# A change to a kernel

A Trainium2 kernel in Tile. Each change is traced through the code before it is run; then its result is given, and at the end why.

## The inputs

The reference program's inputs, by name, type and shape:

~~~text
L0_attn_x: float32 [4, 1024, 128]
L0_attn_time_decay: float32 [1, 1, 128]
L0_attn_time_first: float32 [1, 1, 128]
L0_attn_time_mix_k: float32 [1, 1, 128]
L0_attn_time_mix_v: float32 [1, 1, 128]
L0_attn_time_mix_r: float32 [1, 1, 128]
L0_attn_Wk: float32 [128, 128]
L0_attn_Wv: float32 [128, 128]
L0_attn_Wr: float32 [128, 128]
L0_attn_Wo: float32 [128, 128]
L0_ffn_w_gate: int32 [384, 128]
L0_ffn_w_up: int32 [384, 128]
L0_ffn_w_down: int32 [128, 384]
L1_attn_Wq: float32 [128, 128]
L1_attn_bq: float32 [128]
L1_attn_Wk: float32 [128, 128]
L1_attn_bk: float32 [128]
L1_attn_Wv: float32 [128, 128]
L1_attn_bv: float32 [128]
L1_attn_Wo: float32 [128, 128]
L1_attn_bo: float32 [128]
L1_ffn_ln_gamma: float32 [128]
L1_ffn_ln_beta: float32 [128]
L1_ffn_abel_w: float32 [128, 128]
L1_ffn_abel_b: float32 [128]
L1_ffn_moe_gate_w: float32 [128, 8]
L1_ffn_moe_gate_b: float32 [8]
L1_ffn_ew1: float32 [8, 128, 256]
L1_ffn_eb1: float32 [8, 256]
L1_ffn_ew2: float32 [8, 256, 128]
L1_ffn_eb2: float32 [8, 128]
L1_ffn_gens: float32 [3, 128, 128]
L1_ffn_gc_w: float32 [256, 1]
L1_ffn_gc_b: float32 [1]
~~~

## The kernel

This version passes the check below. Parts that the changes do not touch are left out, as marked.

~~~python
from contextlib import ExitStack
import numpy as np
import concourse.bacc as bacc
import concourse.bass as bass
import concourse.tile as tile
from concourse import mybir
from concourse._compat import with_exitstack
from concourse.bass_utils import run_bass_kernel_spmd
F32 = mybir.dt.float32
F32R = mybir.dt.float32r
BF16 = mybir.dt.bfloat16
I32 = mybir.dt.int32
U32 = mybir.dt.uint32
AF = mybir.ActivationFunctionType
ALU = mybir.AluOpType
AX = mybir.AxisListType
PSUM = bass.MemoryType.PSUM
P = 128
B, T, D = 4, 1024, 128
NT = T // P
HID = 384
NHB = HID // P
H, DH = 16, 8
E, EH = 8, 256
NROT = 3
NS = 2 * T // P + E - 1
NE = D + 2
WB = EH + 2 * NE + 2
WBT = WB + NE // 2
NSQ = 19
LN_EPS = 1e-5
FEPS = 1e-6
NEG = -1e38
CH = 512
NC = T // CH
TC = CH // P
MW = TC * NE
MB = 8
OFFSETS = (0.0, 20.0, 40.0, 60.0, 5.0)
_C = {}
def _const_pack():
    cols = []
    pos = 0
    def add(name, a):
        nonlocal pos
        a = np.asarray(a, np.float32).reshape(P, -1)
        _C[name] = (pos, a.shape[1])
        pos += a.shape[1]
        cols.append(a)
# ... lines 50 to 55 left out
    add("smask", ((p[:, None] % 32) // DH) == (np.arange(32)[None, :] // DH))
    normal = np.arange(NT)[None, :] * P + p[:, None] + 1.0
    add("normal", normal)
    add("inormal", np.float32(1.0) / normal.astype(np.float32))
    add("ekey", np.broadcast_to(E - np.arange(E), (P, E)))
    add("mhalf", np.full((P, NT), -0.5))
    add("stri", p[:, None] < p[None, :])
    add("cap", np.broadcast_to(128.0 * np.arange(E), (P, E)))
    add("tidx", np.broadcast_to(np.arange(NS), (P, NS)))
    return np.concatenate(cols, axis=1)
_CONST = _const_pack()
@with_exitstack
def body(ctx, tc, ap, out):
    nc = tc.nc
    V, S, G, PE = nc.vector, nc.scalar, nc.gpsimd, nc.tensor
    cp = ctx.enter_context(tc.tile_pool(name="cp", bufs=1))
    wp = ctx.enter_context(tc.tile_pool(name="wp", bufs=1))
    sp = ctx.enter_context(tc.tile_pool(name="sp", bufs=2))
    ps = ctx.enter_context(tc.tile_pool(name="ps", bufs=2, space=PSUM))
    dp = ctx.enter_context(tc.tile_pool(name="dp", bufs=1, space=bass.MemoryType.DRAM))
    SPE = [mybir.EngineType.SP]
    def sb(shape, dt, tag, bufs=None):
        return sp.tile(shape, dt, tag=tag, name=nm(tag), bufs=bufs)
    cnt = [0]
    def nm(s):
        cnt[0] += 1
        return f"{s}_{cnt[0]}"
    cur = [0]
    def mid(n, dt=F32):
        if cur[0] == B:
            return sp.tile([P, MW], dt, tag="mx", name=nm(n), bufs=8)
        return sp.tile([P, MW], dt, tag=f"m{cur[0]}", name=nm(n), bufs=MB)
    def pst(tag):
        q = cur[0] % B
        return ps.tile([P, 512], F32, tag=f"q{q}", name=nm(tag), bufs=2)
    cst = cp.tile([P, _CONST.shape[1]], F32, name="cst")
    x = cp.tile([P, B, NT, D], F32, name="x")
    xin = ap["x"].rearrange("b (t p) d -> p b t d", p=P)
    nc.sync.dma_start(x[:, 0], xin[:, 0])
    nc.scalar.dma_start(cst, ap["cst"])
    def C(name):
        o, n = _C[name]
        return cst[:, o:o + n]
    ident = C("ident")
    def load(name, shape, dt=F32, tag=None, eng=None):
        t = (wp if tag is None else sp).tile(shape, dt, tag=tag or nm("w"), name=nm(name))
        (eng or nc.sync).dma_start(t, ap[name])
        return t
    def split(src, shape, name):
        hi = wp.tile(shape, F32R, name=nm(name + "h"))
        lo = wp.tile(shape, F32R, name=nm(name + "l"))
        S.activation(hi, src, AF.Copy)
        V.tensor_tensor(lo, src, hi, ALU.subtract)
        return hi, lo
    def mm3(o, w, c0, c1, yh, yl, start=True, stop=True):
        wh, wl = w
        PE.matmul(o, wh[:, c0:c1], yh, start=start, stop=False)
        PE.matmul(o, wh[:, c0:c1], yl, start=False, stop=False)
        PE.matmul(o, wl[:, c0:c1], yh, start=False, stop=stop)
    def ffn0_weights():
        r = {}
        for n in ("w_gate", "w_up"):
            wi = mid("wi", I32)[:, :HID]
            nc.sync.dma_start(wi, ap[n])
            wf = mid("wf")[:, :HID]
            V.tensor_copy(wf, wi)
            r[n] = split(wf, [P, HID], n)
        wi = mid("wi", I32)[:, :HID].rearrange("p (i d) -> p i d", d=D)
        nc.sync.dma_start(wi, ap["w_down"])
        wd = wp.tile([P, NHB, D], F32, name="wd")
        V.tensor_copy(wd, wi)
        r["w_down"] = wd
        return r
    fw = ffn0_weights()
    for b in range(1, B):
        nc.sync.dma_start(x[:, b], xin[:, b])
    def rwkv_weights():
        r = {}
        r["vec"] = vec = load("rvec", [P, 5])
        om = wp.tile([P, 3], F32, name="om")
        V.tensor_scalar(om, vec[:, 2:5], -1.0, 1.0, ALU.mult, ALU.add)
        wdec = wp.tile([P, 1], F32, name="wdec")
        S.activation(wdec, vec[:, 0:1], AF.Exp)
        V.tensor_scalar(wdec, wdec, -1.0, None, ALU.mult)
        r["w"] = wdec
        r["u"] = vec[:, 1:2]
        for i, n in enumerate(("rWk", "rWv", "rWr")):
            wt = load(n, [P, D], tag="rw")
            m1 = sb([P, D], F32, "rwm")
            V.tensor_scalar(m1, wt, vec[:, 2 + i:3 + i], None, ALU.mult)
            m2 = sb([P, D], F32, "rwm")
            V.tensor_scalar(m2, wt, om[:, i:i + 1], None, ALU.mult)
            r[n] = (split(m1, [P, D], n), split(m2, [P, D], n + "p"))
        r["rWo"] = load("rWo", [P, D])
        return r
    def bias_rows(dst, full, n):
        V.memset(dst, 0.0)
        res = full
        for i in range(3):
            piece = sb([P, n], BF16, "brp")
            V.tensor_copy(piece, res)
            q = 32 * i
            V.tensor_copy(dst[q:q + 1, :], piece[q:q + 1, :])
            if i < 2:
                nxt = sb([P, n], F32, "brr")
                V.tensor_tensor(nxt, res, piece, ALU.subtract)
                res = nxt
    onesb = wp.tile([65, P], BF16, name="onesb")
    V.memset(onesb, 1.0)
    def flow_weights():
        r = {}
        for n in ("fWq", "fWk", "fWv"):
            wt = load(n, [P, D], tag="rw")
            r[n] = split(wt, [P, D], n)
        r["fWo"] = load("fWo", [P, D])
        r["bqk"] = load("fbqk", [P, 2])
        bv = wp.tile([P, D], F32, name="fbv")
        nc.sync.dma_start(bv, ap["fbv"].partition_broadcast(P))
        r["bv"] = bv
        bo = sb([P, D], F32, "fbo")
        nc.sync.dma_start(bo, ap["fbo"].partition_broadcast(P))
        r["bo"] = wp.tile([65, D], BF16, name="borow")
        bias_rows(r["bo"], bo, D)
        return r
    NA = D + E
    def expm_weights():
        A = mid("gens")[:, :NROT * D].rearrange("p (i d) -> p i d", d=D)
# ... lines 183 to 185 left out
        def tr(src):
            pt = pst("T")
            for i in range(NROT):
                PE.transpose(pt[:, i * D:(i + 1) * D], src[:, i, :], ident)
            dst = mid("xm_t")[:, :NROT * D].rearrange("p (i d) -> p i d", d=D)
            S.activation(dst, pt[:, :NROT * D].rearrange("p (i d) -> p i d", d=D), AF.Copy)
            return dst
        def mul(lt, r):
            pm = pst("C")
            for i in range(NROT):
                PE.matmul(pm[:, i * D:(i + 1) * D], lt[:, i, :], r[:, i, :], start=True, stop=True)
            return pm[:, :NROT * D].rearrange("p (i d) -> p i d", d=D)
        at = tr(a0)
        a2 = mid("xm_a2")[:, :NROT * D].rearrange("p (i d) -> p i d", d=D)
# ... lines 200 to 203 left out
        for i in range(1, 9):
            f.append(f[-1] / i)
        h = None
        for c0, c1 in ((6, 7), (4, 5), (2, 3)):
            nh = mid("xm_h")[:, :NROT * D].rearrange("p (i d) -> p i d", d=D)
            V.tensor_scalar(nh, idb, f[c0], None, ALU.mult)
            V.scalar_tensor_tensor(nh, a0, f[c1], nh, ALU.mult, ALU.add)
            if h is not None:
                V.tensor_tensor(nh, nh, mul(a2t, h), ALU.add)
            h = nh
            yield 2.0
        F = mid("xm_f")[:, :NROT * D].rearrange("p (i d) -> p i d", d=D)
        V.tensor_tensor(F, a0, mul(a2t, h), ALU.add)
        for _ in range(NSQ):
# ... lines 218 to 220 left out
            F = F2
            yield 2.2
        ft = tr(F)
        et = mid("xm_et")[:, :NROT * D].rearrange("p (i d) -> p i d", d=D)
        V.tensor_tensor(et, ft, idb, ALU.add)
        gcm = load("gcm", [P, 2])
        ra = sb([P, NE], F32, "xm_r", 2)
        V.memset(ra, 0.0)
        V.tensor_tensor(ra[:, :D], F[:, 2, :], ident, ALU.add)
        pm = pst("C")
        PE.matmul(pm[:, 0:1], et[:, 2, :], gcm[:, 1:2], start=True, stop=True)
        V.tensor_copy(ra[:, D:D + 1], pm[:, 0:1])
        for i in (1, 0):
            pm = pst("C")
            PE.matmul(pm[:, :NE], et[:, i, :], ra, start=True, stop=True)
            ra = sb([P, NE], F32, "xm_r", 2)
            V.tensor_copy(ra, pm[:, :NE])
        return ra
    def moe_weights():
        r = {}
        R = yield from expm_weights()
        gb = load("lgb", [P, 2])
        gamma, beta = gb[:, 0:1], gb[:, 1:2]
        ag = load("agw", [P, NA], tag="agw")
        agg = sb([P, NA], F32, "agg", 1)
        V.tensor_scalar(agg, ag, gamma, None, ALU.mult)
        r["ag"] = split(agg, [P, NA], "ag")
        bb = sb([P, P], F32, "bb", 1)
        V.tensor_copy(bb, beta.to_broadcast([P, P]))
        pm = pst("C")
        PE.matmul(pm[:, :NA], bb, ag, start=True, stop=True)
        agb = sb([P, NA], F32, "agb", 1)
        nc.sync.dma_start(agb, ap["agb"].partition_broadcast(P))
        V.tensor_tensor(agb, agb, pm[:, :NA], ALU.add)
        r["agb"] = wp.tile([65, NA], BF16, name="agrow")
        bias_rows(r["agb"], agb, NA)
        gca = wp.tile([P, D], F32, name="gca")
        nc.sync.dma_start(gca, ap["gca"].partition_broadcast(P))
        r["gca"] = gca
        gcb = wp.tile([P, 1], F32, name="gcb")
# ... lines 261 to 263 left out
        b1 = load("eb1", [P, E * 2], tag="eb1")
        blob = dp.tile([E, P, WBT], F32, name="blob")
        for e in range(E):
            w12 = mid("ew12")[:, :2 * EH].rearrange("p (e h) -> p e h", h=EH)
            nc.sync.dma_start(w12[:, 0], ap["ew1"][:, e, :])
            nc.sync.dma_start(w12[:, 1], ap["ew2"][:, e, :])
            wb = sb([P, WBT], F32, "wbt", 6)
            V.tensor_scalar(wb[:, :EH], w12[:, 0], gamma, None, ALU.mult)
            pw = pst("A")
            for k in range(2):
                PE.matmul(pw[:, k * NE:(k + 1) * NE], w12[:, 1, k * P:(k + 1) * P], R, start=True, stop=True)
                PE.matmul(pw[:, 2 * NE + k:2 * NE + k + 1], w12[:, 0, k * P:(k + 1) * P], beta, start=True, stop=True)
            S.activation(wb[:, EH:EH + 2 * NE], pw[:, :2 * NE], AF.Copy)
            V.tensor_tensor(wb[:, WB - 2:WB], b1[:, 2 * e:2 * e + 2], pw[:, 2 * NE:2 * NE + 2], ALU.add)
            nc.sync.dma_start(blob[e, :, :WB], wb[:, :WB])
            yield 1.5
        b2t = load("eb2", [P, E], tag="eb1")
        pm = pst("C")
        PE.matmul(pm[:E, :NE], b2t, R, start=True, stop=True)
        res = sb([E, NE], F32, "b2r", 2)
        V.tensor_copy(res, pm[:E, :NE])
        b2p = sb([E, 3, NE], BF16, "b2p", 1)
        for i in range(3):
            V.tensor_copy(b2p[:, i, :], res)
            if i < 2:
                nxt = sb([E, NE], F32, "b2r", 2)
                V.tensor_tensor(nxt, res, b2p[:, i, :], ALU.subtract)
                res = nxt
        nc.sync.dma_start(blob[:, 0:3, WB:], b2p.bitcast(F32))
        zt = sb([P, WBT - WB], F32, "zt", 1)
        V.memset(zt, 0.0)
        for e in range(E):
            nc.sync.dma_start(blob[e, 3:, WB:], zt[:P - 3, :])
        r["blob"] = blob
        r["zbuf"] = [dp.tile([NS * P, D], F32, name=f"zbuf{b}") for b in range(B)]
        r["obuf"] = [dp.tile([NS * P, NE], F32, name=f"obuf{b}") for b in range(B)]
        zz = sb([P, D], F32, "zz", 1)
        V.memset(zz, 0.0)
        for b in range(B):
            nc.sync.dma_start(r["zbuf"][b].rearrange("(n p) d -> p n d", p=P),
                              zz.unsqueeze(1).to_broadcast([P, NS, D]))
        r["stri"] = wp.tile([P, P], BF16, name="strib")
        V.tensor_copy(r["stri"], C("stri"))
        r["ones"] = wp.tile([P, P], BF16, name="onesbb")
        V.memset(r["ones"], 1.0)
        return r
    def stats(b, inner=False):
        st = sb([P, NT, 6], F32, "st", 4)
        for t in range(NT):
            V.bn_stats(st[:, t, :], x[:, b, t, :])
        s = sb([P, 8, NT], F32, "lns", 4)
        nmean, var, dl, rs = s[:, 0], s[:, 1], s[:, 2], s[:, 3]
        V.tensor_tensor(nmean, st[:, :, 1], st[:, :, 4], ALU.add)
        V.tensor_tensor(dl, st[:, :, 1], st[:, :, 4], ALU.subtract)
        V.tensor_scalar(nmean, nmean, -0.5, None, ALU.mult)
        V.tensor_tensor(var, st[:, :, 2], st[:, :, 5], ALU.add)
        V.tensor_tensor(dl, dl, dl, ALU.mult)
        V.tensor_scalar(dl, dl, 0.25, LN_EPS, ALU.mult, ALU.add)
        V.scalar_tensor_tensor(s[:, 4], var, 1.0 / D, dl, ALU.mult, ALU.add)
        G.tensor_tensor(rs, s[:, 4], C("mhalf"), ALU.pow)
        if not inner:
            return nmean, rs, None, None
        V.tensor_tensor(s[:, 5], rs, rs, ALU.mult)
        V.tensor_scalar(s[:, 6], s[:, 5], -LN_EPS, 1.0 + LN_EPS, ALU.mult, ALU.add)
        G.tensor_tensor(s[:, 7], s[:, 6], C("mhalf"), ALU.pow)
        V.tensor_tensor(s[:, 7], s[:, 7], rs, ALU.mult)
        sc = sb([P, 2, NT], F32, "lnx", 4)
        V.tensor_scalar(sc[:, 0], rs, 0.5, 1.0, ALU.mult, ALU.add)
        V.scalar_tensor_tensor(sc[:, 1], rs, 0.5, nmean, ALU.mult, ALU.mult)
        return nmean, s[:, 7], sc[:, 0], sc[:, 1]
    def tok(n):
        return mid(n)[:, :CH].rearrange("p (t d) -> p t d", d=D)
    def norm_T(b, c, nmean, rs, yh, yl, eng):
        y = tok("y")
        for i in range(TC):
            t = TC * c + i
            eng.tensor_scalar(y[:, i, :], x[:, b, t, :], nmean[:, t:t + 1], rs[:, t:t + 1], ALU.add, ALU.mult)
        pt = pst("T")
        for i in range(TC):
            PE.transpose(pt[:, i * P:(i + 1) * P], y[:, i, :], ident)
        S.activation(yh, pt, AF.Copy)
        V.tensor_tensor(yl, pt, yh, ALU.subtract)
        return y
    def xchunk(b, c):
        return x[:, b, TC * c:TC * c + TC, :].rearrange("p t d -> p (t d)")
    def ffn0(b):
        nmean, rs, _, _ = stats(b)
        yield 1.0
        for c in range(NC):
# ... lines 353 to 357 left out
            for hb in range(NHB):
# ... lines 359 to 364 left out
                V.tensor_tensor(sg, sg, pu, ALU.mult)
                hid.append(sg)
                yield 1.3
            pc = pst("C")
# ... lines 369 to 374 left out
            yield 2.6
    def rwkv(b):
        rw = need("rw")
        nmean, rs, _, _ = stats(b)
        yield 1.0
        w, u = rw["w"], rw["u"]
        cr = sb([P, 4], F32R, "rcr", 4)
        cf = sb([P, 3], F32, "rcf", 4)
        for c in range(NC):
            yh = mid("yh", F32R)[:, :CH + 2]
            yl = mid("yl", F32R)[:, :CH + 2]
            pp = mid("pp")[:, :CH + 1]
            aa = mid("raa")[:, :CH + 1]
            bb = mid("rbb")[:, :CH + 1]
            if c == 0:
                V.memset(yh[:, 0:2].bitcast(F32), 0.0)
                V.memset(yl[:, 0:2].bitcast(F32), 0.0)
                V.memset(pp[:, 0:1], NEG)
                V.memset(aa[:, 0:1], 0.0)
                V.memset(bb[:, 0:1], 0.0)
            else:
                V.tensor_copy(yh[:, 0:2], cr[:, 0:2])
                V.tensor_copy(yl[:, 0:2], cr[:, 2:4])
                for i, t in enumerate((pp, aa, bb)):
                    V.tensor_copy(t[:, 0:1], cf[:, i:i + 1])
            norm_T(b, c, nmean, rs, yh[:, 2:], yl[:, 2:], G)
            yield 0.5
# ... lines 402 to 438 left out
            den = mid("rden")[:, :CH]
            V.tensor_tensor(den, e1, bb[:, :CH], ALU.mult)
            V.tensor_tensor(den, den, e2, ALU.add)
            G.tensor_tensor(e2, e2, v, ALU.mult)
# ... lines 443 to 456 left out
            V.tensor_tensor(xs, xs, pc, ALU.add)
            yield 2.0
    def moe(b, ff):
        mw = need("mw")
        nmean, rs, xs_s, xs_t = stats(b, inner=True)
        yield 1.0
        g = sb([P, 10, NT], F32, "gsm", 4)
        m1, m2, w2, w1, gl, ga, gm, kmax = (g[:, i] for i in range(8))
        lg = sb([P, NT, E], F32, "lg")
        zs_, abs_ = [], []
        for c in range(NC):
            zh = mid("yh", F32R)[:, :CH]
            zl = mid("yl", F32R)[:, :CH]
            zs_.append(norm_T(b, c, nmean, rs, zh, zl, V))
            ab = tok("abel")
            abs_.append(ab)
            for t2 in range(TC // 2):
                pc = pst("C").rearrange("p (a n) -> p a n", a=2)
                t0 = TC * c + 2 * t2
                for i in range(2):
                    ts_ = slice((2 * t2 + i) * P, (2 * t2 + i + 1) * P)
                    o = pc[:, i, :NA]
                    PE.matmul(o, zh[:, ts_], mw["ag"][0], start=True, stop=False)
                    PE.matmul(o, zh[:, ts_], mw["ag"][1], start=False, stop=False)
                    PE.matmul(o, zl[:, ts_], mw["ag"][0], start=False, stop=False)
                    PE.matmul(o, onesb, mw["agb"], start=False, stop=True)
                V.tensor_copy(lg[:, t0:t0 + 2, :], pc[:, :, D:NA])
                S.activation(ab[:, 2 * t2:2 * t2 + 2, :], pc[:, :, :D], AF.Gelu)
                yield 0.8
        def bc(a):
            return a.unsqueeze(2).to_broadcast([P, NT, E])
        ek = C("ekey").unsqueeze(1).to_broadcast([P, NT, E])
        oh = sb([P, 2, NT, E], F32, "oh")
# ... lines 490 to 501 left out
        pc = pst("C")
        rk = pc[:, :NT * E].rearrange("p (t e) -> p t e", e=E)
        cn = pc[:, NT * E:NT * E + E]
        PE.matmul(rk, mw["stri"], oa, start=True, stop=False, skip_group_check=True)
        for t in range(NT - 1):
            PE.matmul(rk[:, t + 1:, :], mw["ones"], oa[:, t:t + 1, :].to_broadcast([P, NT - 1 - t, E]),
                      start=False, stop=t == NT - 2, skip_group_check=True)
        for t in range(NT):
            PE.matmul(cn, mw["ones"], oa[:, t, :], start=t == 0, stop=t == NT - 1, skip_group_check=True)
        cmp_ = sb([P, E, E], F32, "cmp")
        V.tensor_tensor(cmp_, cn.unsqueeze(2).to_broadcast([P, E, E]), C("cap").unsqueeze(1).to_broadcast([P, E, E]),
# ... lines 513 to 516 left out
        V.tensor_tensor(nt[:, 2], nt[:, 1], nt[:, 0], ALU.subtract)
        rks = sb([P, NT, E], F32, "rks")
        V.scalar_tensor_tensor(rks, nt[:, 2].unsqueeze(1).to_broadcast([P, NT, E]), float(P), rk, ALU.mult, ALU.add)
        sl = sb([P, 2, NT, E], F32, "sl")
        V.tensor_tensor(sl, oh, rks.unsqueeze(1).to_broadcast([P, 2, NT, E]), ALU.mult)
        slf = sb([P, 2, NT], F32, "slf")
        V.tensor_reduce(slf, sl, AX.X, ALU.add)
        sli = sb([P, 2, NT], I32, "sli", 4)
        V.tensor_copy(sli, slf)
        tc_ = sb([P, NS, E], F32, "tcmp")
        V.tensor_tensor(tc_, nt[:, 1].unsqueeze(1).to_broadcast([P, NS, E]),
                        C("tidx").unsqueeze(2).to_broadcast([P, NS, E]), ALU.is_le)
        tef = sb([P, NS], F32, "tef")
        V.tensor_reduce(tef, tc_, AX.X, ALU.add)
        te = sb([P, NS], I32, "te", 4)
        V.tensor_scalar(te, tef, float(E - 1), None, ALU.min)
        yield 1.5
        key = f"sc{ff}_{b}"
        zbuf, obuf = mw["zbuf"][b], mw["obuf"][b]
        for t in range(NT):
            for k in range(2):
                r = G.indirect_dma_start(out=zbuf[:, :],
                                         out_offset=bass.IndirectOffsetOnAxis(ap=sli[:, k, t:t + 1].bitcast(U32), axis=0),
                                         in_=zs_[t // TC][:, t % TC, :], in_offset=None)
                tc.declare_no_dep(r.ins, group=key, reason="the slots of different tokens differ")
                tc.add_to_no_dep_group(key, r.ins)
            if t % 2:
                yield 1.5
        V.tensor_tensor(w2, m2, m1, ALU.subtract)
        S.activation(w2, w2, AF.Tanh, scale=0.5)
        V.tensor_scalar(w1, w2, -0.5, 0.5, ALU.mult, ALU.add)
        V.tensor_scalar(w2, w2, 0.5, 0.5, ALU.mult, ALU.add)
        junk = sb([P, D], F32, "junk")
        for t in range(NT):
            V.scalar_tensor_tensor(junk, abs_[t // TC][:, t % TC, :], 1.0, mw["gca"], ALU.mult, ALU.mult,
                                   accum_out=gl[:, t:t + 1])
        yield 1.0
        zv = zbuf.rearrange("(n p) d -> p n d", p=P)
        ov = obuf.rearrange("(n p) d -> p n d", p=P)
        for n0 in range(0, NS, 4):
            nn = min(4, NS - n0)
            zs = tok("zs")
            nc.sync.dma_start(zs[:, :nn], zv[:, n0:n0 + nn, :])
# ... lines 560 to 563 left out
            V.tensor_copy(zT[:, :nn * P], pt[:, :nn * P])
            osb = mid("osb").rearrange("p (n d) -> p n d", d=NE)
            for i0 in range(0, nn, 2):
                pc = pst("C").rearrange("p (a n) -> p a n", a=2)
                n2 = min(2, nn - i0)
                for i in range(n2):
                    n = n0 + i0 + i
                    ev = nc.values_load(te[0:1, n:n + 1], engines=SPE, min_val=0, max_val=E - 1,
                                        skip_runtime_bounds_check_because="clamped to the last expert on the chip")
                    wb = sb([P, WBT], F32, "wbt", 6)
                    nc.sync.dma_start(wb, mw["blob"][bass.ds(ev, 1), :, :].rearrange("a p n -> (a p) n"))
                    pa = pst("AF"[n % 2])
                    hh = sb([P, 2, P], F32, "mh", 6)
                    for k in range(2):
                        PE.matmul(pa[:, k * P:(k + 1) * P], wb[:, k * P:(k + 1) * P],
                                  zT[:, (i0 + i) * P:(i0 + i + 1) * P], start=True, stop=True)
                        S.activation(hh[:, k], pa[:, k * P:(k + 1) * P], AF.Gelu, bias=wb[:, WB - 2 + k:WB - 1 + k])
                    for k in range(2):
                        PE.matmul(pc[:, i, :NE], hh[:, k], wb[:, EH + k * NE:EH + (k + 1) * NE], start=k == 0, stop=False)
                    PE.matmul(pc[:, i, :NE], mw["ones"][0:3, :], wb[0:3, WB:].bitcast(BF16), start=False, stop=True)
                    yield 1.1
                V.tensor_copy(osb[:, i0:i0 + n2, :], pc[:, :n2, :NE])
            nc.sync.dma_start(ov[:, n0:n0 + nn, :], osb[:, :nn])
        eo = {}
        for c in range(NC):
            for k in range(2):
                eo[k, c] = e_ = mid("eo").rearrange("p (t d) -> p t d", d=NE)
                for i in range(TC):
                    t = TC * c + i
                    G.indirect_dma_start(out=e_[:, i, :], out_offset=None, in_=obuf[:, :],
                                         in_offset=bass.IndirectOffsetOnAxis(ap=sli[:, k, t:t + 1].bitcast(U32), axis=0))
                yield 2.0
        for c in range(NC):
# ... lines 597 to 607 left out
                xt = x[:, b, t, :]
                S.activation(xt, xt, AF.Identity, scale=xs_s[:, t:t + 1], bias=xs_t[:, t:t + 1])
                V.scalar_tensor_tensor(xt, abs_[c][:, i, :], ga[:, t:t + 1], xt, ALU.mult, ALU.add)
                V.scalar_tensor_tensor(xt, eo[0, c][:, i, :D], w1[:, t:t + 1], xt, ALU.mult, ALU.add)
                V.scalar_tensor_tensor(xt, eo[1, c][:, i, :D], w2[:, t:t + 1], xt, ALU.mult, ALU.add)
            yield 2.0
    qexp = [cp.tile([P, 4, CH], F32, name=f"qexp{i}") for i in range(2)]
    for q_ in qexp:
        G.memset(q_, 0.0)
    qi = [0]
    def flow(b):
        aw = need("aw")
        nmean, rs, _, _ = stats(b)
        yield 1.0
        ones = C("ones")[:, 0:1].to_broadcast([P, CH])
        m32 = C("mask32").unsqueeze(1).to_broadcast([P, 16, 32])
        car = sb([P, 4], F32, "fcar", 4)
        cs_prev = st_prev = None
        def dots(a, c2):
            pc = pst("C")
            o = pc[:, :2 * TC * H].rearrange("p (s t h) -> p s t h", s=2, h=H)
            for s_, src in ((0, a), (1, c2)):
                for t in range(TC):
                    PE.matmul(o[:, s_, t, :], src[:, t * P:(t + 1) * P], C("heads"), start=True, stop=True)
            return o
        def widen(src):
            wd = mid("fwd")[:, :CH]
            S.activation(wd.rearrange("p (a d) -> p a d", d=DH),
                         src.rearrange("p t h -> p (t h)").unsqueeze(2).to_broadcast([P, TC * H, DH]), AF.Copy)
            pt = pst("T")
            for i in range(TC):
                PE.transpose(pt[:, i * P:(i + 1) * P], wd[:, i * P:(i + 1) * P], ident)
            return pt
        def scan(dst, src, j, c):
            V.tensor_tensor_scan(dst, ones, src, FEPS if c == 0 else car[:, j:j + 1], ALU.mult, ALU.add)
            if c < NC - 1:
                V.tensor_copy(car[:, j:j + 1], dst[:, CH - 1:CH])
        for c in range(NC):
            tsl = slice(TC * c, TC * c + TC)
# ... lines 647 to 677 left out
            qs = mid("fqs")[:, :CH]
            scan(ks, k, 0, c)
            V.scalar_tensor_tensor(ks, q, FEPS, ks, ALU.add, ALU.mult)
            scan(qs, q, 1, c)
            V.scalar_tensor_tensor(qs, k, FEPS, qs, ALU.add, ALU.mult)
            dd = dots(ks, qs)
            rec = sb([P, 2, TC, H], F32, "frec", 4)
            V.reciprocal(rec, dd)
            sis = sb([P, 2, TC, H], F32, "fsis", 3)
            V.tensor_tensor(sis, rec, nrm, ALU.mult)
            yield 2.5
            kso = mid("fkso")[:, :CH]
            qsi = mid("fqsi")[:, :CH]
            V.tensor_tensor(kso, k, widen(sis[:, 1]), ALU.mult)
            V.tensor_tensor(qsi, q, widen(sis[:, 0]), ALU.mult)
            ks = mid("fks")[:, :CH]
            qs = mid("fqs")[:, :CH]
            scan(ks, kso, 2, c)
            V.scalar_tensor_tensor(ks, q, FEPS, ks, ALU.add, ALU.mult)
            scan(qs, qsi, 3, c)
            V.scalar_tensor_tensor(qs, k, FEPS, qs, ALU.add, ALU.mult)
            yield 2.5
            d2 = dots(ks, qs)
            cons = sb([P, 2, TC, H], F32, "fsis", 3)
            V.tensor_tensor(cons, d2, inrm, ALU.mult)
            sal = sb([P, TC, H], F32, "fsal")
            S.activation(sal, cons[:, 0], AF.Sigmoid)
            cs_ = sb([P, TC, H], F32, "fcs", 4)
            S.activation(cs_, cons[:, 1], AF.Exp)
            V.tensor_tensor(sal, sal, rec[:, 0], ALU.mult)
            qp = mid("fqp")[:, :CH]
            V.tensor_tensor(qp, q, widen(sal), ALU.mult)
            qx = qexp[qi[0] % 2]
            qi[0] += 1
            for g in range(4):
                for hh in range(4):
                    r0 = 32 * g + 8 * hh
                    nc.sync.dma_start(qx[r0:r0 + 8, hh, :], qp[r0:r0 + 8, :])
            yield 1.5
            pc = pst("C")
            cso = pc[:, :TC * H].rearrange("p (t h) -> p t h", h=H)
            mms = [(cso, "tri", cs_)]
            for t in range(TC - 1):
                mms.append((cso[:, t + 1:, :], "ones", cs_[:, t:t + 1, :].to_broadcast([P, TC - 1 - t, H])))
            if cs_prev is not None:
                for t in range(TC):
                    mms.append((cso, "ones", cs_prev[:, t:t + 1, :].to_broadcast([P, TC, H])))
            for i, (o, w, r) in enumerate(mms):
                PE.matmul(o, C(w), r, start=i == 0, stop=i == len(mms) - 1, skip_group_check=True)
            cs_prev = cs_
            rc = sb([P, TC, H], F32, "frc")
            V.reciprocal(rc, cso)
            V.tensor_tensor(rc, rc, cs_, ALU.mult)
            V.tensor_tensor(rc, rc, nrm[:, 0], ALU.mult)
            vv = v.rearrange("p t (h m) -> p (t h) m", m=DH)
            V.tensor_tensor(vv, vv, rc.rearrange("p t h -> p (t h)").unsqueeze(2).to_broadcast([P, TC * H, DH]), ALU.mult)
            yield 1.5
            st = sb([P, 4 * TC + 1, 32], F32, "fst", 3)
            if st_prev is None:
                V.memset(st[:, 0, :], 0.0)
            else:
                V.tensor_copy(st[:, 0, :], st_prev[:, 4 * TC, :])
            st_prev = st
            for t in range(TC):
                pf = pst("F")[:, :P].rearrange("p (c n) -> p c n", c=4)
                for cc in range(4):
                    for g in range(4):
                        PE.matmul(pf[32 * g:32 * g + 32, cc, :], kt[0:32 * (cc + 1), t, 32 * g:32 * g + 32],
                                  v[0:32 * (cc + 1), t, 32 * g:32 * g + 32], start=True, stop=True)
                V.tensor_tensor(st[:, 4 * t + 1:4 * t + 5, :], pf,
                                st[:, 4 * t:4 * t + 1, :].to_broadcast([P, 4, 32]), ALU.add)
            stm = mid("stm")[:, :CH].rearrange("p (n m) -> p n m", m=32)
            G.tensor_tensor(stm, st[:, :4 * TC, :], C("smask").unsqueeze(1).to_broadcast([P, 4 * TC, 32]), ALU.mult)
            yield 2.6
            pms = []
            for gp in range(2):
# ... lines 754 to 762 left out
                for g2 in range(2):
                    pm = mid("fpm")[:, :CH].rearrange("p (t h i) -> p t h i", t=4, h=4)
                    V.tensor_tensor(pm.rearrange("p t h i -> p (t h) i"), pfs[g2].rearrange("p t h i -> p (t h) i"),
                                    m32, ALU.mult)
                    pms.append(pm)
                yield 2.4
            osb = sb([P, 4, CH], F32, "fosb")
            osr = osb.rearrange("p h (t c i) -> p c t h i", t=4, c=4)
            for cp_ in range(2):
                pos = [pst("F").rearrange("p (t h i) -> p t h i", t=4, h=4) for _ in range(2)]
                for t in range(TC):
                    for c2 in range(2):
                        cc = 2 * cp_ + c2
# ... lines 776 to 784 left out
            for g in range(4):
                for hh in range(4):
                    r0 = 32 * g + 8 * hh
                    nc.sync.dma_start(oe[r0:r0 + 8, :], osb[r0:r0 + 8, hh, :])
            pa = pst("A")
            for n in range(16):
# ... lines 791 to 797 left out
            for t in range(TC):
                o = pc[:, t * P:(t + 1) * P]
                PE.matmul(o, oe[:, t * P:(t + 1) * P], aw["fWo"], start=True, stop=False)
                PE.matmul(o, onesb, aw["bo"], start=False, stop=True)
            xs = xchunk(b, c)
            V.tensor_tensor(xs, xs, pc, ALU.add)
            yield 1.2
    done = {}
    def prep():
        done["rw"] = rwkv_weights()
        yield 2.0
        done["mw"] = yield from moe_weights()
        done["aw"] = flow_weights()
        yield 2.0
    prep_g = prep()
    def need(n):
        me = cur[0]
        cur[0] = B
        while n not in done:
            next(prep_g)
        cur[0] = me
        return done[n]
    xo = out.rearrange("b (t p) d -> p b t d", p=P)
    def stream(b):
        yield from ffn0(b)
        yield from rwkv(b)
        yield from ffn0(b)
        yield from moe(b, 0)
        yield from flow(b)
        yield from moe(b, 1)
        nc.sync.dma_start(xo[:, b], x[:, b])
    live = [[OFFSETS[b], b, stream(b)] for b in range(B)] + [[OFFSETS[B], B, prep_g]]
    while live:
        e_ = min(live, key=lambda v: (v[0], v[1]))
        try:
            cur[0] = e_[1]
            e_[0] += next(e_[2])
        except StopIteration:
            live.remove(e_)
def kernel(**inputs):
# ... lines 838 to 870 left out
    for n, v in f.items():
        v = np.ascontiguousarray(v)
        arrays["in_" + n] = v
        ap[n] = nc.dram_tensor("in_" + n, v.shape, mybir.dt.from_np(v.dtype), kind="ExternalInput").ap()
    out = nc.dram_tensor("out", (B, T, D), F32, kind="ExternalOutput").ap()
# ... lines 876 to 880 left out
~~~

## The check

Each version is built for the chip and then run in the instruction-level simulator with its race detector on. The run must end, and the outputs must be finite and agree with the reference within bounds. A version can fail by a data race, a semaphore race, a deadlock, NaN or inf, wrong values, a read of memory that it has not written, or a refusal by the build. The simulator fills memory that was never written with NaN and refuses most reads of bytes that still belong to an earlier tile. Tile gives a tile its slot at its first write; tiles of one tag take their slots in the order in which the code first writes them, while other ready work may be reordered; a deadlock over slots is found when the kernel is built.

## Change 1, to the kernel above

~~~diff
--- before.py
+++ after.py
@@ -74,7 +74,9 @@
     ps = ctx.enter_context(tc.tile_pool(name="ps", bufs=2, space=PSUM))
     dp = ctx.enter_context(tc.tile_pool(name="dp", bufs=1, space=bass.MemoryType.DRAM))
     SPE = [mybir.EngineType.SP]
-    def sb(shape, dt, tag, bufs=None):
+    def sb(shape, dt, tag, bufs=1):
+        return sp.tile(shape, dt, tag=f"{tag}{cur[0]}", name=nm(tag), bufs=bufs)
+    def shared(shape, dt, tag, bufs):
         return sp.tile(shape, dt, tag=tag, name=nm(tag), bufs=bufs)
     cnt = [0]
     def nm(s):
@@ -98,7 +100,7 @@
         return cst[:, o:o + n]
     ident = C("ident")
     def load(name, shape, dt=F32, tag=None, eng=None):
-        t = (wp if tag is None else sp).tile(shape, dt, tag=tag or nm("w"), name=nm(name))
+        t = wp.tile(shape, dt, name=nm(name)) if tag is None else mid(name, dt)[:, :shape[1]]
         (eng or nc.sync).dma_start(t, ap[name])
         return t
     def split(src, shape, name):
@@ -141,9 +143,9 @@
         r["u"] = vec[:, 1:2]
         for i, n in enumerate(("rWk", "rWv", "rWr")):
             wt = load(n, [P, D], tag="rw")
-            m1 = sb([P, D], F32, "rwm")
+            m1 = mid("rwm")[:, :D]
             V.tensor_scalar(m1, wt, vec[:, 2 + i:3 + i], None, ALU.mult)
-            m2 = sb([P, D], F32, "rwm")
+            m2 = mid("rwm")[:, :D]
             V.tensor_scalar(m2, wt, om[:, i:i + 1], None, ALU.mult)
             r[n] = (split(m1, [P, D], n), split(m2, [P, D], n + "p"))
         r["rWo"] = load("rWo", [P, D])
@@ -152,12 +154,12 @@
         V.memset(dst, 0.0)
         res = full
         for i in range(3):
-            piece = sb([P, n], BF16, "brp")
+            piece = mid("brp", BF16)[:, :n]
             V.tensor_copy(piece, res)
             q = 32 * i
             V.tensor_copy(dst[q:q + 1, :], piece[q:q + 1, :])
             if i < 2:
-                nxt = sb([P, n], F32, "brr")
+                nxt = mid("brr")[:, :n]
                 V.tensor_tensor(nxt, res, piece, ALU.subtract)
                 res = nxt
     onesb = wp.tile([65, P], BF16, name="onesb")
@@ -172,7 +174,7 @@
         bv = wp.tile([P, D], F32, name="fbv")
         nc.sync.dma_start(bv, ap["fbv"].partition_broadcast(P))
         r["bv"] = bv
-        bo = sb([P, D], F32, "fbo")
+        bo = mid("fbo")[:, :D]
         nc.sync.dma_start(bo, ap["fbo"].partition_broadcast(P))
         r["bo"] = wp.tile([65, D], BF16, name="borow")
         bias_rows(r["bo"], bo, D)
@@ -224,7 +226,7 @@
         et = mid("xm_et")[:, :NROT * D].rearrange("p (i d) -> p i d", d=D)
         V.tensor_tensor(et, ft, idb, ALU.add)
         gcm = load("gcm", [P, 2])
-        ra = sb([P, NE], F32, "xm_r", 2)
+        ra = mid("xm_r")[:, :NE]
         V.memset(ra, 0.0)
         V.tensor_tensor(ra[:, :D], F[:, 2, :], ident, ALU.add)
         pm = pst("C")
@@ -233,7 +235,7 @@
         for i in (1, 0):
             pm = pst("C")
             PE.matmul(pm[:, :NE], et[:, i, :], ra, start=True, stop=True)
-            ra = sb([P, NE], F32, "xm_r", 2)
+            ra = mid("xm_r")[:, :NE]
             V.tensor_copy(ra, pm[:, :NE])
         return ra
     def moe_weights():
@@ -242,14 +244,14 @@
         gb = load("lgb", [P, 2])
         gamma, beta = gb[:, 0:1], gb[:, 1:2]
         ag = load("agw", [P, NA], tag="agw")
-        agg = sb([P, NA], F32, "agg", 1)
+        agg = mid("agg")[:, :NA]
         V.tensor_scalar(agg, ag, gamma, None, ALU.mult)
         r["ag"] = split(agg, [P, NA], "ag")
-        bb = sb([P, P], F32, "bb", 1)
+        bb = mid("bb")[:, :P]
         V.tensor_copy(bb, beta.to_broadcast([P, P]))
         pm = pst("C")
         PE.matmul(pm[:, :NA], bb, ag, start=True, stop=True)
-        agb = sb([P, NA], F32, "agb", 1)
+        agb = mid("agb")[:, :NA]
         nc.sync.dma_start(agb, ap["agb"].partition_broadcast(P))
         V.tensor_tensor(agb, agb, pm[:, :NA], ALU.add)
         r["agb"] = wp.tile([65, NA], BF16, name="agrow")
@@ -267,7 +269,7 @@
             w12 = mid("ew12")[:, :2 * EH].rearrange("p (e h) -> p e h", h=EH)
             nc.sync.dma_start(w12[:, 0], ap["ew1"][:, e, :])
             nc.sync.dma_start(w12[:, 1], ap["ew2"][:, e, :])
-            wb = sb([P, WBT], F32, "wbt", 6)
+            wb = shared([P, WBT], F32, "wbt", 6)
             V.tensor_scalar(wb[:, :EH], w12[:, 0], gamma, None, ALU.mult)
             pw = pst("A")
             for k in range(2):
@@ -280,24 +282,24 @@
         b2t = load("eb2", [P, E], tag="eb1")
         pm = pst("C")
         PE.matmul(pm[:E, :NE], b2t, R, start=True, stop=True)
-        res = sb([E, NE], F32, "b2r", 2)
+        res = mid("b2r")[:E, :NE]
         V.tensor_copy(res, pm[:E, :NE])
-        b2p = sb([E, 3, NE], BF16, "b2p", 1)
+        b2p = mid("b2p", BF16)[:E, :3 * NE].rearrange("e (i n) -> e i n", n=NE)
         for i in range(3):
             V.tensor_copy(b2p[:, i, :], res)
             if i < 2:
-                nxt = sb([E, NE], F32, "b2r", 2)
+                nxt = mid("b2r")[:E, :NE]
                 V.tensor_tensor(nxt, res, b2p[:, i, :], ALU.subtract)
                 res = nxt
         nc.sync.dma_start(blob[:, 0:3, WB:], b2p.bitcast(F32))
-        zt = sb([P, WBT - WB], F32, "zt", 1)
+        zt = mid("zt")[:, :WBT - WB]
         V.memset(zt, 0.0)
         for e in range(E):
             nc.sync.dma_start(blob[e, 3:, WB:], zt[:P - 3, :])
         r["blob"] = blob
         r["zbuf"] = [dp.tile([NS * P, D], F32, name=f"zbuf{b}") for b in range(B)]
         r["obuf"] = [dp.tile([NS * P, NE], F32, name=f"obuf{b}") for b in range(B)]
-        zz = sb([P, D], F32, "zz", 1)
+        zz = mid("zz")[:, :D]
         V.memset(zz, 0.0)
         for b in range(B):
             nc.sync.dma_start(r["zbuf"][b].rearrange("(n p) d -> p n d", p=P),
@@ -308,10 +310,10 @@
         V.memset(r["ones"], 1.0)
         return r
     def stats(b, inner=False):
-        st = sb([P, NT, 6], F32, "st", 4)
+        st = sb([P, NT, 6], F32, "st")
         for t in range(NT):
             V.bn_stats(st[:, t, :], x[:, b, t, :])
-        s = sb([P, 8, NT], F32, "lns", 4)
+        s = sb([P, 8, NT], F32, "lns")
         nmean, var, dl, rs = s[:, 0], s[:, 1], s[:, 2], s[:, 3]
         V.tensor_tensor(nmean, st[:, :, 1], st[:, :, 4], ALU.add)
         V.tensor_tensor(dl, st[:, :, 1], st[:, :, 4], ALU.subtract)
@@ -327,7 +329,7 @@
         V.tensor_scalar(s[:, 6], s[:, 5], -LN_EPS, 1.0 + LN_EPS, ALU.mult, ALU.add)
         G.tensor_tensor(s[:, 7], s[:, 6], C("mhalf"), ALU.pow)
         V.tensor_tensor(s[:, 7], s[:, 7], rs, ALU.mult)
-        sc = sb([P, 2, NT], F32, "lnx", 4)
+        sc = sb([P, 2, NT], F32, "lnx")
         V.tensor_scalar(sc[:, 0], rs, 0.5, 1.0, ALU.mult, ALU.add)
         V.scalar_tensor_tensor(sc[:, 1], rs, 0.5, nmean, ALU.mult, ALU.mult)
         return nmean, s[:, 7], sc[:, 0], sc[:, 1]
@@ -378,8 +380,8 @@
         nmean, rs, _, _ = stats(b)
         yield 1.0
         w, u = rw["w"], rw["u"]
-        cr = sb([P, 4], F32R, "rcr", 4)
-        cf = sb([P, 3], F32, "rcf", 4)
+        cr = sb([P, 4], F32R, "rcr")
+        cf = sb([P, 3], F32, "rcf")
         for c in range(NC):
             yh = mid("yh", F32R)[:, :CH + 2]
             yl = mid("yl", F32R)[:, :CH + 2]
@@ -460,7 +462,7 @@
         mw = need("mw")
         nmean, rs, xs_s, xs_t = stats(b, inner=True)
         yield 1.0
-        g = sb([P, 10, NT], F32, "gsm", 4)
+        g = sb([P, 10, NT], F32, "gsm")
         m1, m2, w2, w1, gl, ga, gm, kmax = (g[:, i] for i in range(8))
         lg = sb([P, NT, E], F32, "lg")
         zs_, abs_ = [], []
@@ -521,14 +523,14 @@
         V.tensor_tensor(sl, oh, rks.unsqueeze(1).to_broadcast([P, 2, NT, E]), ALU.mult)
         slf = sb([P, 2, NT], F32, "slf")
         V.tensor_reduce(slf, sl, AX.X, ALU.add)
-        sli = sb([P, 2, NT], I32, "sli", 4)
+        sli = sb([P, 2, NT], I32, "sli")
         V.tensor_copy(sli, slf)
         tc_ = sb([P, NS, E], F32, "tcmp")
         V.tensor_tensor(tc_, nt[:, 1].unsqueeze(1).to_broadcast([P, NS, E]),
                         C("tidx").unsqueeze(2).to_broadcast([P, NS, E]), ALU.is_le)
         tef = sb([P, NS], F32, "tef")
         V.tensor_reduce(tef, tc_, AX.X, ALU.add)
-        te = sb([P, NS], I32, "te", 4)
+        te = sb([P, NS], I32, "te")
         V.tensor_scalar(te, tef, float(E - 1), None, ALU.min)
         yield 1.5
         key = f"sc{ff}_{b}"
@@ -546,7 +548,7 @@
         S.activation(w2, w2, AF.Tanh, scale=0.5)
         V.tensor_scalar(w1, w2, -0.5, 0.5, ALU.mult, ALU.add)
         V.tensor_scalar(w2, w2, 0.5, 0.5, ALU.mult, ALU.add)
-        junk = sb([P, D], F32, "junk")
+        junk = shared([P, D], F32, "junk", 1)
         for t in range(NT):
             V.scalar_tensor_tensor(junk, abs_[t // TC][:, t % TC, :], 1.0, mw["gca"], ALU.mult, ALU.mult,
                                    accum_out=gl[:, t:t + 1])
@@ -570,10 +572,10 @@
                     n = n0 + i0 + i
                     ev = nc.values_load(te[0:1, n:n + 1], engines=SPE, min_val=0, max_val=E - 1,
                                         skip_runtime_bounds_check_because="clamped to the last expert on the chip")
-                    wb = sb([P, WBT], F32, "wbt", 6)
+                    wb = shared([P, WBT], F32, "wbt", 6)
                     nc.sync.dma_start(wb, mw["blob"][bass.ds(ev, 1), :, :].rearrange("a p n -> (a p) n"))
                     pa = pst("AF"[n % 2])
-                    hh = sb([P, 2, P], F32, "mh", 6)
+                    hh = shared([P, 2, P], F32, "mh", 6)
                     for k in range(2):
                         PE.matmul(pa[:, k * P:(k + 1) * P], wb[:, k * P:(k + 1) * P],
                                   zT[:, (i0 + i) * P:(i0 + i + 1) * P], start=True, stop=True)
@@ -621,7 +623,7 @@
         yield 1.0
         ones = C("ones")[:, 0:1].to_broadcast([P, CH])
         m32 = C("mask32").unsqueeze(1).to_broadcast([P, 16, 32])
-        car = sb([P, 4], F32, "fcar", 4)
+        car = sb([P, 4], F32, "fcar")
         cs_prev = st_prev = None
         def dots(a, c2):
             pc = pst("C")
@@ -681,9 +683,9 @@
             scan(qs, q, 1, c)
             V.scalar_tensor_tensor(qs, k, FEPS, qs, ALU.add, ALU.mult)
             dd = dots(ks, qs)
-            rec = sb([P, 2, TC, H], F32, "frec", 4)
+            rec = sb([P, 2, TC, H], F32, "frec")
             V.reciprocal(rec, dd)
-            sis = sb([P, 2, TC, H], F32, "fsis", 3)
+            sis = sb([P, 2, TC, H], F32, "fsis", 2)
             V.tensor_tensor(sis, rec, nrm, ALU.mult)
             yield 2.5
             kso = mid("fkso")[:, :CH]
@@ -698,11 +700,11 @@
             V.scalar_tensor_tensor(qs, k, FEPS, qs, ALU.add, ALU.mult)
             yield 2.5
             d2 = dots(ks, qs)
-            cons = sb([P, 2, TC, H], F32, "fsis", 3)
+            cons = sb([P, 2, TC, H], F32, "fsis", 2)
             V.tensor_tensor(cons, d2, inrm, ALU.mult)
             sal = sb([P, TC, H], F32, "fsal")
             S.activation(sal, cons[:, 0], AF.Sigmoid)
-            cs_ = sb([P, TC, H], F32, "fcs", 4)
+            cs_ = sb([P, TC, H], F32, "fcs", 2)
             S.activation(cs_, cons[:, 1], AF.Exp)
             V.tensor_tensor(sal, sal, rec[:, 0], ALU.mult)
             qp = mid("fqp")[:, :CH]
@@ -732,7 +734,7 @@
             vv = v.rearrange("p t (h m) -> p (t h) m", m=DH)
             V.tensor_tensor(vv, vv, rc.rearrange("p t h -> p (t h)").unsqueeze(2).to_broadcast([P, TC * H, DH]), ALU.mult)
             yield 1.5
-            st = sb([P, 4 * TC + 1, 32], F32, "fst", 3)
+            st = sb([P, 4 * TC + 1, 32], F32, "fst", 2)
             if st_prev is None:
                 V.memset(st[:, 0, :], 0.0)
             else:
@@ -766,7 +768,7 @@
                                     m32, ALU.mult)
                     pms.append(pm)
                 yield 2.4
-            osb = sb([P, 4, CH], F32, "fosb")
+            osb = shared([P, 4, CH], F32, "fosb", 2)
             osr = osb.rearrange("p h (t c i) -> p c t h i", t=4, c=4)
             for cp_ in range(2):
                 pos = [pst("F").rearrange("p (t h i) -> p t h i", t=4, h=4) for _ in range(2)]
~~~

### Trace

1. The diff, hunk by hunk.
- `sb`: tag becomes `f"{tag}{cur[0]}"`, default `bufs` None (the pool's 2) becomes 1. New `shared` keeps the plain tag.
- `load`: a tagged load ("rw", "agw", "eb1") takes `mid(name, dt)[:, :shape[1]]`.
- `rwkv_weights`, `bias_rows`, `flow_weights`: "rwm", "brp", "brr", "fbo" move to `mid`.
- `expm_weights`, `moe_weights`: "xm_r", "agg", "bb", "agb", "b2r", "b2p", "zt", "zz" move to `mid`; "wbt" becomes `shared`, 6.
- `stats`, `rwkv`, `moe`: "st", "lns", "lnx", "rcr", "rcf", "gsm", "sli", "te" go from 4 to 1 per stream; "junk" shared 1, "wbt" and "mh" shared 6.
- `flow`: "fcar", "frec" 1; "fsis", "fcs", "fst" 2, per stream; "fosb" shared 2.
- Unedited `sb` calls ("lg", "oh", "cmp", "rks", "sl", "slf", "tcmp", "tef", "fsal", "frc") go from 2 slots in all to 1 in each of four streams.

2. Which suffix does a tile get? The driver sets `cur[0] = e_[1]` before each `next`, so streams give 0 to 3. `need` sets `cur[0] = B` around `next(prep_g)` and restores it. Preparation therefore takes tag `mx`, 8 slots of [P, 520]. The suffix is consistent.

3. Does R, held in one `mx` slot, block the tag? `ra = mid("xm_r")` becomes `R`, read by every trip of `for e in range(E)`. After it come ag, agg, bb, agb, brp, brr, brp, brr, brp, b1 and eight w12. If slots went strictly round, brr number two would need R's slot. The passing code already holds `abs_` in tag m0 while 18 tiles (zs, zT, osb over six trips) pass through 8 slots, so slots come from a free pool. Live at most in `bias_rows`: R, a piece, and agb with one residue or two residues: 4 of 8. In the expert loop: R, b1 and w12 at trip 0, trip 4 and trip 7 alike: two held, six free. After it: R, b2t, res, nxt, b2p. The peak is below 8, and the suspicion closes.

4. Do the moved views fit? `b2p`: 3*130 = 390 of 520 bf16 elements; `b2p.bitcast(F32)` gives [8, 3, 65], matching `blob[:, 0:3, WB:]` with WBT-WB = 583-518 = 65. Row 520 and step 130 are even. agw: 136 of 520. `zt[:P - 3, :]` is 65 wide. Each is written before its first read; `V.memset(ra, 0.0)` covers all 130 columns. Legal.

5. One slot in `stats`: does a second tile meet a live first? "lns" holds nmean and rs until the last `norm_T` of the block, and the stream's next `stats` is called only after that. At most one is live per stream. The same goes for "gsm", "sli", "te", "rcr", "rcf", each made once per block. Closed.

6. `flow`, NC = 2. "fsis": sis in slot 0, cons in slot 1; at c=1 sis needs slot 0, whose readers `widen(sis[:, 1])` and `widen(sis[:, 0])` are earlier. "fcs": c=0 is kept as `cs_prev`, c=1 takes the other: 2 suffice. "fst": c=0 is read at `V.tensor_copy(st[:, 0, :], st_prev[:, 4 * TC, :])`, c=1 takes the second. The next `flow` of that stream does not exist. No slot cycle in the printed lines; lines 647 to 677 are left out.

7. "junk" with 1 slot: only the discarded main output, written on VectorE; a later stream waits for earlier writers. "fosb" at 2, "wbt" and "mh" at 6 keep the earlier counts under one name. Nothing changes for these three.

8. Space: four streams now each own what was shared, so is there room? Bytes per partition, 32-byte padding. `cp`: cst about 655 columns, 2624 (lines 50 to 55 are left out; ident, ones, tri at 128, heads 16, mask32 32 are taken from their uses); x 4*8*128*4 = 16384; qexp 2*8192 = 16384. Sum 35392.
Mids: five tags, 8 slots, 2080 bytes: 83200. Running 118592.

9. `wp`: gate and up splits 6144, wd 1536, rvec/om/wdec 96, rwkv splits 12*512 = 6144, rWo 512, onesb 256, flow splits 3072, fWo/bqk/fbv/borow 1312, gcm and lgb 64, ag split 1088, agrow 288, gca and gcb 544, strib and onesbb 512. Sum 21568. Running 140160.

10. `sp` before the change. Large: wbt 6*2336 = 14016, mh 6144, fosb 16384, fst 3*2176 = 6528. Remaining kept tags add 16384: junk 1024, st 768, lns 1024, lnx 256, rcr/rcf 256, gsm 1280, lg 512, oh 1024, cmp 512, rks 512, sl 1024, slf 128, sli 256, tcmp 1472, tef 192, te 384, fcar 128, frec 2048, fsis 1536, fsal 512, fcs 1024, frc 512. Total 59456. The tags moved to `mid` held rw 1024, rwm 1024, brp 576, brr 1088, fbo 1024, xm_r 1088, agw 1088, agg 544, bb 512, agb 544, eb1 128, b2r 1088, b2p 800, zt 288, zz 512 = 11328. So 70784, and the whole was 140160 + 70784 = 210944.

11. The limit: the Trainium skill (SBUF — State Buffer) gives 224 KiB active less 16 KiB of DMA-descriptor scratch, about 208 KiB = 212992. The passing version fits with 2048 bytes over for unprinted tiles, so the sum agrees with its passing.

12. `sp` after. Shared: 14016 + 6144 + 16384 + 512 = 37056. Per stream: st 192, lns 256, lnx 64, rcr/rcf 64, gsm 320, lg 256, oh 512, cmp 256, rks 256, sl 512, slf/sli 128, tcmp 23*8*4 = 736, tef/te 192, fcar 32, frec 512, fsis 1024, fsal 256, fcs 512, frc 256, fst 2*2176 = 4352. Sum 10688, times 4 = 42752. `sp` is 79808, and the whole 140160 + 79808 = 219968.

13. 219968 - 212992 = 6976 bytes too many, before `nt` and other unprinted tiles, which only add. The main growth is "fst", 6528 to 17408; the 11328 bytes freed do not cover growth of about 20 KiB. The unprinted constants would have to be negative to close it.

14. Weighing: slots, views and tag order close in steps 3 to 7. The space excess does not depend on any schedule and is met at allocation, before a simulated instruction. The remaining doubt is the exact limit the builder uses. The forecast is that the build refuses the kernel for lack of SBUF space.

Verdict before the run: the build refuses it (chance of passing: 14 in 100).

### Result

The version was refused by the build.

~~~text
ValueError: Not enough space for pool "sp" with 160.0625 kb per partition, max_allocated=0 in MemoryType.SB. There was 152.21875 kb per partition left
  Pool allocated at kernel.py:73
  line 879, in kernel: body(tc, ap, out)
~~~

## Trying a fix

Steps 12 and 13 found this fault. The message's 160.0625 kb for "sp", mids included, exceed its 152.21875 kb by 8032 bytes. The "fst" line adds 10880 of them: eight 2176-byte slots against three. One shared set of three, as before, covers the shortage alone.

~~~diff
--- before.py
+++ after.py
@@ -735,5 +735,5 @@
             V.tensor_tensor(vv, vv, rc.rearrange("p t h -> p (t h)").unsqueeze(2).to_broadcast([P, TC * H, DH]), ALU.mult)
             yield 1.5
-            st = sb([P, 4 * TC + 1, 32], F32, "fst", 2)
+            st = shared([P, 4 * TC + 1, 32], F32, "fst", 3)
             if st_prev is None:
                 V.memset(st[:, 0, :], 0.0)
~~~

The pool falls to 163904 - 10880 = 153024 bytes, against 155872 available, so 2848 bytes stay free. Streams compete for "fst" again, but the yields and the code order are those of the passing version, where three slots sufficed. Every other small tag stays per stream. The remaining risk is a tile in the left-out lines that outlives its single slot, which the space refusal would have hidden. Chance of passing: 85 in 100.

The patched version passed the check.

The pass confirms that this build accepts 153024 bytes for "sp" and that three shared "fst" slots suffice; the patched version was not run on a chip. The patch cures the fault and gives up the per-stream "fst" tag. "adds 10880 of them" cannot be a share of 8032: 10880 is the tag's growth. "Every other small tag stays per stream" is false: `junk = shared([P, D], F32, "junk", 1)`. Fewer "wbt" and "mh" slots might also have made room, untested.

## Why change 1 failed

A pool reserves fixed bytes per partition for all its tags, used at the same moment or not, and the open pools together must fit SBUF; the Trainium skill (SBUF — State Buffer) leaves about 208 KiB usable. A suffix per stream turns one reservation into four. Before the change the plain tag protected these lines: four streams drew on one small set of slots, whose size did not grow with the streams.

On a chip. The build refuses this version, so no program exists and nothing reaches a chip.

The trace in hindsight. The step that decided it is step 13, on the sums of steps 8 to 12. Its 6976 bytes are 1056 below the message's shortage: 896 in "sp" (163904 against 163008) and 160 that the unprinted tiles or a slightly lower limit leave open. Step 13 allowed for this with "other unprinted tiles, which only add". Step 8 rested on constant widths from left-out lines, step 3 on the left-out allocation of `zT`, step 5 partly on left-out `ffn0`, step 6 on left-out lines in `flow`. The result settles the doubt of step 14 as far as the verdict needs. The pass of the patched version agrees with the slot and view conclusions of steps 3 to 7, step 6's two "fst" slots per stream apart.

To carry over. When a change adds a per-stream suffix to pool tags, multiply each tag's padded bytes by slots and by streams, subtract what is freed, and compare the sum over all open pools with the roughly 208 KiB per partition that the skill page gives.
